# A change to a kernel

A Trainium2 kernel in Tile for eight cores. Each change is traced through the code before it is run; then its result is given, and at the end why.

## The inputs

From the reference program:

~~~python
kernel_name = 'mk_macaron_d2_jaxref_r4_cdb059'
~~~

The reference program's inputs, by name, type and shape, before any split over the cores:

~~~text
L0_attn_emb: bfloat16 [8, 512, 256]
L0_attn_W1: bfloat16 [256, 256]
L0_attn_W2: bfloat16 [256, 256]
L0_attn_W3: bfloat16 [256, 256]
L0_attn_Wo: bfloat16 [256, 256]
L0_ffn_gate_w: bfloat16 [2, 256]
L0_ffn_w1: bfloat16 [2, 256, 1024]
L0_ffn_b1: bfloat16 [2, 1024]
L0_ffn_w2: bfloat16 [2, 1024, 256]
L0_ffn_b2: bfloat16 [2, 256]
L0_ffn_sw1: bfloat16 [256, 1024]
L0_ffn_sb1: bfloat16 [1024]
L0_ffn_sw2: bfloat16 [1024, 256]
L0_ffn_sb2: bfloat16 [256]
L1_attn_Wq: bfloat16 [256, 1024]
L1_attn_Wk: bfloat16 [256, 256]
L1_attn_Wv: bfloat16 [256, 256]
L1_attn_Wo: bfloat16 [1024, 256]
L1_ffn_w_gate: bfloat16 [704, 256]
L1_ffn_w_up: bfloat16 [704, 256]
L1_ffn_w_down: bfloat16 [256, 704]
~~~

## The kernel

This version passes the check below.

~~~python
import math
import numpy as np
import ml_dtypes
import concourse.bass as bass
import concourse.tile as tile
from concourse import mybir
BF = mybir.dt.bfloat16
F32 = mybir.dt.float32
U16 = mybir.dt.uint16
U32 = mybir.dt.uint32
I32 = mybir.dt.int32
ALU = mybir.AluOpType
ACTF = mybir.ActivationFunctionType
AX = mybir.AxisListType
ALL = ("core_a", "core_b", "hbm")
def input_shard_spec():
    return {
        "L0_attn_emb": (ALL, None, None),
        "L1_ffn_w_down": (ALL, None),
    }
def _consts():
    ident = np.eye(128, dtype=np.float32)
    r0 = np.zeros((128, 128), np.float32)
    for i in range(0, 128, 2):
        r0[i + 1, i] = -1.0
        r0[i, i + 1] = 1.0
    r1 = np.zeros((128, 128), np.float32)
    for h in range(0, 128, 64):
        for i in range(32):
            r1[h + i + 32, h + i] = -1.0
            r1[h + i, h + i + 32] = 1.0
    mats = np.concatenate([ident, r0, r1], axis=1).astype(ml_dtypes.bfloat16)
    inv0 = (1.0 / 10000.0 ** (np.arange(0, 32, 2, dtype=np.float32) / np.float32(32))).astype(np.float32)
    t0 = (np.arange(64)[None, :] * 8 + np.arange(8)[:, None]).astype(np.float32)
    f0 = np.repeat(inv0, 2)[:, None, None] * t0[None]
    f0 = np.tile(f0.reshape(32, 512), (4, 1)).astype(np.float32)
    inv1 = (1.0 / 10000.0 ** (np.arange(0, 64, 2, dtype=np.float32) / np.float32(64))).astype(np.float32)
    f1 = np.concatenate([inv1, inv1])[:, None] * np.arange(512, dtype=np.float32)[None]
    f1 = np.tile(f1, (2, 1)).astype(np.float32)
    tabs = np.concatenate([np.cos(f0), np.sin(f0), np.cos(f1), np.sin(f1)], axis=1).astype(ml_dtypes.bfloat16)
    return mats, tabs
class K:
    pass
def kernel(tc: tile.TileContext, ins: dict, outs: list) -> None:
    nc = tc.nc
    from contextlib import ExitStack
    with ExitStack() as ctx:
        _build(ctx, tc, nc, ins, outs)
def _build(ctx, tc, nc, ins, outs):
    P = 128
    out = outs[0]
    cst = ctx.enter_context(tc.tile_pool(name="cst", bufs=1))
    wk = ctx.enter_context(tc.tile_pool(name="wk", bufs=2))
    sm = ctx.enter_context(tc.tile_pool(name="sm", bufs=4))
    ps = ctx.enter_context(tc.psum_pool(name="ps", bufs=1))
    def big():
        return ps.tile([P, 2, 512], F32, name="big", tag="big", bufs=2)
    def acc(tag="acc"):
        return ps.tile([P, 512], F32, name=tag, tag=tag, bufs=2)
    def trp(cols, tag="acc"):
        return ps.tile([P, cols], BF, name=tag + "t", tag=tag, bufs=2)
    mats_np, tabs_np = _consts()
    mats_d = nc.inline_tensor(mats_np, name="c_mats")
    tabs_d = nc.inline_tensor(tabs_np, name="c_tabs")
    pid = nc.sync.partition_id()
    blk = tc.block(schedule_with_timeline_sim=True)
    blk.__enter__()
    xb16 = cst.tile([P, 4, 256], BF, name="xb16")
    xv = ins["L0_attn_emb"][0, :, :].rearrange("(t p) e -> p t e", p=P)
    nc.sync.dma_start(xb16[:, 0:2, :], xv[:, 0:2, :])
    gw = cst.tile([P, 2, 256], BF, name="gw")
    nc.scalar.dma_start(gw[:], ins["L0_ffn_gate_w"][:, :].partition_broadcast(P))
    mats = cst.tile([P, 384], BF, name="mats")
    nc.scalar.dma_start(mats[:], mats_d[:, :])
    ident = mats[:, 0:128]
    nc.sync.dma_start(xb16[:, 2:4, :], xv[:, 2:4, :])
    bias_r = cst.tile([24, 128], BF, name="bias_r")
    nc.scalar.dma_start(bias_r[0:16, :], ins["L0_ffn_b1"][:, :].rearrange("e (j p) -> (e j) p", p=P))
    nc.scalar.dma_start(bias_r[16:24, :], ins["L0_ffn_sb1"][:].rearrange("(j p) -> j p", p=P))
    b2r = cst.tile([3, 256], BF, name="b2r")
    nc.scalar.dma_start(b2r[0:2, :], ins["L0_ffn_b2"][:, :])
    nc.scalar.dma_start(b2r[2:3, :], ins["L0_ffn_sb2"][:].rearrange("(o n) -> o n", o=1))
    w1 = []
    w2 = []
    for e in range(3):
        a = cst.tile([P, 2, 1024], BF, name=f"w1_{e}")
        b = cst.tile([P, 8, 256], BF, name=f"w2_{e}")
        src1 = ins["L0_ffn_sw1"][:, :] if e == 2 else ins["L0_ffn_w1"][e, :, :]
        src2 = ins["L0_ffn_sw2"][:, :] if e == 2 else ins["L0_ffn_w2"][e, :, :]
        w1.append((a, src1))
        w2.append((b, src2))
    for e in (2, 0, 1):
        nc.sync.dma_start(w1[e][0][:], w1[e][1].rearrange("(k p) n -> p k n", p=P))
        nc.sync.dma_start(w2[e][0][:], w2[e][1].rearrange("(j p) n -> p j n", p=P))
    w1 = [a for a, _ in w1]
    w2 = [a for a, _ in w2]
    gu_raw = cst.tile([88, 2, 256], BF, name="gu_raw")
    for i, nm in enumerate(("L1_ffn_w_gate", "L1_ffn_w_up")):
        v = ins[nm][:, :].rearrange("(b j) k -> j b k", j=16)
        for jj in range(2):
            nc.sync.dma_start(
                gu_raw[jj * 44 : (jj + 1) * 44, i, :], v[bass.ds(pid * 2 + jj, 1), :, :].rearrange("o b k -> (o b) k")
            )
    dn_raw = cst.tile([32, 704], BF, name="dn_raw")
    nc.sync.dma_start(dn_raw[:], ins["L1_ffn_w_down"][:, :])
    tabs = cst.tile([P, 4, 512], BF, name="tabs")
    nc.sync.dma_start(tabs[:], tabs_d[:, :].rearrange("p (a f) -> p a f", a=4))
    wa_raw = cst.tile([P, 4, 2, 256], BF, name="wa_raw")
    for i, nm in enumerate(("L0_attn_W1", "L0_attn_W2", "L0_attn_W3", "L0_attn_Wo")):
        nc.sync.dma_start(wa_raw[:, i, :, :], ins[nm][:, :].rearrange("(m p) e -> p m e", p=P))
    wq_raw = cst.tile([P, 2, 1024], BF, name="wq_raw")
    nc.sync.dma_start(wq_raw[:], ins["L1_attn_Wq"][:, :].rearrange("(k p) n -> p k n", p=P))
    wkv = cst.tile([P, 2, 2, 256], BF, name="wkv")
    nc.sync.dma_start(wkv[:, :, 0, :], ins["L1_attn_Wk"][:, :].rearrange("(k p) n -> p k n", p=P))
    nc.sync.dma_start(wkv[:, :, 1, :], ins["L1_attn_Wv"][:, :].rearrange("(k p) n -> p k n", p=P))
    wo1 = cst.tile([P, 8, 256], BF, name="wo1")
    nc.sync.dma_start(wo1[:], ins["L1_attn_Wo"][:, :].rearrange("(c p) n -> p c n", p=P))
    X = [cst.tile([P, 256], F32, name=f"X{t}") for t in range(4)]
    mhalf = cst.tile([P, 2], F32, name="mhalf")
    nc.gpsimd.memset(mhalf[:], -0.5)
    ones = cst.tile([P, 128], BF, name="ones")
    nc.vector.memset(ones[:], 1.0)
    gd = cst.tile([P, 256], F32, name="gd")
    nc.vector.tensor_sub(gd[:], gw[:, 1, :], gw[:, 0, :])
    bt = trp(32)
    nc.tensor.transpose(bt[:, 0:24], bias_r[:], ident[0:24, 0:24])
    bias = cst.tile([P, 24], F32, name="bias")
    nc.vector.tensor_copy(bias[:], bt[:, 0:24])
    wq = cst.tile([P, 2, 1024], BF, name="wq")
    wo_pm = cst.tile([P, 2, 256], BF, name="wo_pm")
    def ln_stats(src):
        st = sm.tile([P, 6], F32, name="st")
        nc.vector.bn_stats(st[:], src)
        mv = sm.tile([P, 2], F32, name="mv")
        nc.vector.bn_aggr(mv[:], st[:])
        ve = sm.tile([P, 1], F32, name="ve")
        nc.gpsimd.tensor_scalar(ve[:], mv[:, 1:2], 1e-5, None, ALU.add)
        rs = sm.tile([P, 1], F32, name="rs")
        nc.gpsimd.tensor_tensor(rs[:], ve[:], mhalf[:, 0:1], ALU.pow)
        return mv, rs
    def normed(src, dst, mv, rs, act=False):
        if act:
            nb = sm.tile([P, 1], F32, name="nb")
            nc.vector.scalar_tensor_tensor(nb[:], mv[:, 0:1], -1.0, rs[:], ALU.mult, ALU.mult)
            nc.scalar.activation(dst, src, ACTF.Identity, bias=nb[:], scale=rs[:])
            return
        nc.vector.tensor_scalar(dst, src, mv[:, 0:1], rs[:], ALU.subtract, ALU.mult)
    flip = [0]
    def evac(dst, src):
        flip[0] ^= 1
        if flip[0]:
            nc.vector.tensor_copy(dst, src)
        else:
            nc.scalar.copy(dst, src)
    den = cst.tile([P, 96], F32, name="den")
    flags = cst.tile([P, 8, 2], BF, name="flags")
    def guard_send():
        lo = sm.tile([P, 96], F32, name="lo", bufs=1)
        nc.vector.tensor_scalar(lo[:], den[:], 1e-30, None, ALU.is_gt)
        ok = sm.tile([P, 96], BF, name="okb", bufs=1)
        nc.vector.scalar_tensor_tensor(ok[:], den[:], 1e30, lo[:], ALU.is_lt, ALU.mult)
        okm = sm.tile([P, 1], F32, name="okm", bufs=1)
        nc.vector.tensor_reduce(okm[:], ok[:], axis=AX.X, op=ALU.min)
        bad = sm.tile([P, 2], BF, name="bad", bufs=1)
        nc.vector.tensor_scalar(bad[:], okm[:].to_broadcast([P, 2]), -1.0, 1.0, ALU.mult, ALU.add)
        a = acc()
        nc.tensor.matmul(a[:, 0:2], lhsT=ones[:], rhs=bad[:], start=True, stop=True)
        fl = sm.tile([P, 2], BF, name="fl", bufs=1)
        nc.vector.tensor_copy(fl[:], a[:, 0:2])
        with tc.collective(replica_groups=[list(range(8))], shared_outs=[flags[:]], sems=1) as cc:
            (recv,) = cc.sems
            inc = cc.remote_dma_broadcast_einops(flags[:], fl[:], remote_sem=recv, repeat="R p f -> S p R f")
            cc.wait_inc(recv, inc, acquire=[flags[:]])
    def guard_value():
        m = sm.tile([1, 1], I32, name="anybad", bufs=1)
        nc.vector.tensor_reduce(m[:], flags[0:1, :, :], axis=AX.XY, op=ALU.max)
        return nc.values_load(m[0:1, 0:1], min_val=0, max_val=128)
    def true_max_exp(dst, lhsT, rhs, scale):
        sp = big()
        nc.tensor.matmul(sp[:, 0, :], lhsT=lhsT, rhs=rhs, start=True, stop=True)
        mx = sm.tile([P, 1], F32, name="mx")
        nc.vector.tensor_reduce(mx[:], sp[:, 0, :], axis=AX.X, op=ALU.max)
        nm = sm.tile([P, 1], F32, name="nm")
        nc.vector.tensor_scalar(nm[:], mx[:], -scale, None, ALU.mult)
        e = wk.tile([P, 512], BF, name="esafe", tag="A")
        nc.scalar.activation(e[:], sp[:, 0, :], ACTF.Exp, bias=nm[:], scale=scale)
        tp = trp(512)
        for kt in range(4):
            nc.tensor.transpose(tp[:, kt * 128 : (kt + 1) * 128], e[:, kt * 128 : (kt + 1) * 128], ident)
        nc.scalar.copy(dst, tp[:].rearrange("p (k q) -> p k q", k=4))
    def ffn0_prep(tiles, hold, first):
        nt = len(tiles)
        xT = wk.tile([P, 3, 2, nt * 128], BF, name=f"xT{nt}")
        hold.append(xT)
        src = [xb16[:, t, :] if first else X[t][:] for t in tiles]
        lns = [ln_stats(s) for s in src]
        yield 1.5
        for q in range(nt):
            mv, rs = lns[q]
            xn = wk.tile([P, 3, 256], BF, name="xn3")
            junk = wk.tile([P, 256], F32, name="junk", bufs=1)
            g = sm.tile([P, 1], F32, name="g")
            nc.vector.scalar_tensor_tensor(
                junk[:], src[q], mv[:, 0:1], gd[:], ALU.subtract, ALU.mult, accum_out=g[:]
            )
            m1 = sm.tile([P, 1], F32, name="m1")
            nc.vector.tensor_scalar(m1[:], g[:], 0.0, None, ALU.is_gt)
            normed(src[q], xn[:, 2, :], mv, rs)
            nc.vector.tensor_scalar(xn[:, 1, :], xn[:, 2, :], m1[:], None, ALU.mult)
            nc.vector.tensor_sub(xn[:, 0, :], xn[:, 2, :], xn[:, 1, :])
            yield 1.0
            tp = trp(768, "fa" if first else "acc")
            for e in (2, 1, 0):
                for k in range(2):
                    nc.tensor.transpose(
                        tp[:, (e * 2 + k) * 128 : (e * 2 + k + 1) * 128], xn[:, e, k * 128 : (k + 1) * 128], ident
                    )
            tv = tp[:].rearrange("p (e k t) -> p e k t", e=3, k=2)
            nc.scalar.copy(xT[:, 2, :, q * 128 : (q + 1) * 128], tv[:, 2, :, :])
            nc.vector.tensor_copy(xT[:, 0:2, :, q * 128 : (q + 1) * 128], tv[:, 0:2, :, :])
            yield 0.5
    def ffn0_main(tiles, hold, first, dve):
        xT = hold[0]
        nt = len(tiles)
        ac = acc("fa" if first else "acc")
        nc.tensor.matmul(
            ac[:, 0 : nt * 256],
            lhsT=ones[0:3, :],
            rhs=b2r[:, :].unsqueeze(1).to_broadcast([3, nt, 256]),
            start=True,
            stop=False,
        )
        todo = []
        def second(item):
            n, e, j, hT = item
            for q in range(nt):
                nc.tensor.matmul(
                    ac[:, q * 256 : (q + 1) * 256],
                    lhsT=hT[:, q * 128 : (q + 1) * 128],
                    rhs=w2[e][:, j, :],
                    start=False,
                    stop=(n == 23 and q == nt - 1),
                )
        n = 0
        for e in (2, 0, 1):
            for jp in range(4):
                hp = big()
                for ji in range(2):
                    j = jp * 2 + ji
                    for k in range(2):
                        nc.tensor.matmul(
                            hp[:, ji, 0 : nt * 128],
                            lhsT=w1[e][:, k, j * 128 : (j + 1) * 128],
                            rhs=xT[:, e, k, :],
                            start=(k == 0),
                            stop=(k == 1),
                        )
                    hT = wk.tile([P, nt * 128], BF, name=f"hT{nt}", bufs=6)
                    bc = bias[:, e * 8 + j : e * 8 + j + 1]
                    if n % dve != dve - 1:
                        nc.scalar.activation(hT[:], hp[:, ji, 0 : nt * 128], ACTF.Relu, bias=bc)
                    else:
                        nc.vector.tensor_scalar(hT[:], hp[:, ji, 0 : nt * 128], bc, 0.0, ALU.add, ALU.max)
                    todo.append((n, e, j, hT))
                    n += 1
                    if len(todo) > (3 if nt == 2 else 4):
                        second(todo.pop(0))
                    yield 0.27 * nt
        while todo:
            second(todo.pop(0))
        yield 0.5
        for q in range(nt):
            t = tiles[q]
            src = xb16[:, t, :] if first else X[t][:]
            nc.vector.scalar_tensor_tensor(X[t][:], ac[:, q * 256 : (q + 1) * 256], 0.5, src, ALU.mult, ALU.add)
        yield 0.5
    waT = cst.tile([P, 3, 2, 256], BF, name="waT")
    woT = cst.tile([P, 2, 256], BF, name="woT")
    def attn0_weights():
        for m in range(2):
            nc.gpsimd.tensor_copy(
                wo_pm[:, m, :].rearrange("p (q s) -> p q s", q=8),
                wa_raw[:, 3, m, :].rearrange("p (s q) -> p q s", q=8),
            )
        for k in range(2):
            for cp in range(2):
                nc.gpsimd.tensor_copy(
                    wq[:, k, cp * 512 : (cp + 1) * 512].rearrange("p (g e d) -> p g e d", g=4, e=2),
                    wq_raw[:, k, cp * 512 : (cp + 1) * 512].rearrange("p (e g d) -> p g e d", e=2, g=4),
                )
        for i in range(3):
            tp = trp(512, "acc")
            for m in range(2):
                for k in range(2):
                    nc.tensor.transpose(
                        tp[:, k * 256 + m * 128 : k * 256 + (m + 1) * 128],
                        wa_raw[:, i, m, k * 128 : (k + 1) * 128],
                        ident,
                    )
            evac(waT[:, i, :, :], tp[:].rearrange("p (k n) -> p k n", k=2))
            yield 2.0
        tp = trp(512, "acc")
        for m in range(2):
            for kc in range(2):
                nc.tensor.transpose(
                    tp[:, kc * 256 + m * 128 : kc * 256 + (m + 1) * 128],
                    wo_pm[:, m, kc * 128 : (kc + 1) * 128],
                    ident,
                )
        evac(woT[:], tp[:].rearrange("p (k n) -> p k n", k=2))
        yield 0.5
    o0 = cst.tile([P, 4, 256], BF, name="o0")
    def attn0(t, safe=False):
        xT = wk.tile([P, 2, 128], BF, name="xTa")
        mv, rs = ln_stats(X[t][:])
        yield 1.5
        xn = wk.tile([P, 256], BF, name="xn1")
        normed(X[t][:], xn[:], mv, rs)
        tp = trp(256)
        for k in range(2):
            nc.tensor.transpose(tp[:, k * 128 : (k + 1) * 128], xn[:, k * 128 : (k + 1) * 128], ident)
        nc.vector.tensor_copy(xT[:], tp[:].rearrange("p (k t) -> p k t", k=2))
        yield 0.8
        qk = acc()
        for pb in range(8):
            for k in range(2):
                for w in range(2):
                    for g in range(2):
                        r = 32 * (2 * w + g)
                        nc.tensor.matmul(
                            qk[r : r + 32, pb * 64 : (pb + 1) * 64],
                            lhsT=waT[:, w, k, pb * 32 : (pb + 1) * 32],
                            rhs=xT[:, k, g * 64 : (g + 1) * 64],
                            start=(k == 0),
                            stop=(k == 1),
                            tile_position=(0, r),
                        )
        qkb = wk.tile([P, 512], BF, name="qkb", tag="qkb", bufs=2)
        nc.scalar.copy(qkb[:], qk[:])
        A = wk.tile([P, 512], BF, name="A0", tag="A")
        B = wk.tile([P, 512], BF, name="B0", tag="B")
        nc.vector.tensor_mul(A[:], qkb[:], tabs[:, 0, :])
        nc.vector.tensor_mul(B[:], qkb[:], tabs[:, 1, :])
        yield 1.5
        vp = acc()
        for g in range(2):
            for o in range(2):
                for k in range(2):
                    nc.tensor.matmul(
                        vp[64 * o : 64 * o + 64, g * 128 : (g + 1) * 128],
                        lhsT=xT[:, k, g * 64 : (g + 1) * 64],
                        rhs=waT[:, 2, k, :].rearrange("p (kt o d) -> p o kt d", o=2, d=32)[:, o, :, :],
                        start=(k == 0),
                        stop=(k == 1),
                    )
        v0 = wk.tile([P, 2, 4, 33], BF, name="v0")
        nc.gpsimd.memset(v0[:], 1.0)
        nc.vector.tensor_copy(v0[:, :, :, 0:32], vp[:, 0:256].rearrange("p (g kt d) -> p g kt d", g=2, kt=4))
        yield 0.5
        rp = big()
        for w in range(2):
            m = slice(64 * w, 64 * w + 64)
            nc.tensor.matmul(rp[0:64, w, :], lhsT=ident[:, m], rhs=A[:], start=True, stop=False)
            nc.tensor.matmul(
                rp[0:64, w, :], lhsT=mats[:, 128 + 64 * w : 192 + 64 * w], rhs=B[:], start=False, stop=True
            )
        qkT = wk.tile([64, 2, 512], BF, name="qkT0", bufs=2)
        nc.scalar.copy(
            qkT[:, 0, :].rearrange("p (u b s) -> p b u s", u=2, b=8),
            rp[0:64, 0, :].rearrange("p (b u s) -> p b u s", b=8, u=2),
        )
        nc.vector.tensor_copy(qkT[:, 1, :], rp[0:64, 1, :])
        yield 1.5
        ex = wk.tile([P, 4, 2, 512], BF, name="ex", tag="ex")
        for g in range(2 if safe else 0):
            for c in range(4):
                true_max_exp(
                    ex[:, :, g, c * 128 : (c + 1) * 128],
                    qkT[32 * g : 32 * g + 32, 0, c * 128 : (c + 1) * 128],
                    qkT[32 * g : 32 * g + 32, 1, :],
                    1.0 / math.sqrt(8.0),
                )
        for kt in range(0 if safe else 4):
            sp = big()
            for g in range(2):
                nc.tensor.matmul(
                    sp[:, g, :],
                    lhsT=qkT[32 * g : 32 * g + 32, 1, kt * 128 : (kt + 1) * 128],
                    rhs=qkT[32 * g : 32 * g + 32, 0, :],
                    start=True,
                    stop=True,
                )
            nc.scalar.activation(ex[:, kt, :, :], sp[:], ACTF.Exp, scale=1.0 / math.sqrt(8.0))
            yield 0.9
        yield 0.5
        ac = acc()
        for g in range(2):
            for c in range(4):
                for kt in range(4):
                    nc.tensor.matmul(
                        ac[:, (c * 2 + g) * 33 : (c * 2 + g + 1) * 33],
                        lhsT=ex[:, kt, g, c * 128 : (c + 1) * 128],
                        rhs=v0[:, g, kt, :],
                        start=(kt == 0),
                        stop=(kt == 3),
                    )
        a = ac[:, 0:264].rearrange("p (c g d) -> p c g d", c=4, g=2)
        rd = den[:, t * 8 : t * 8 + 8].rearrange("p (c g d) -> p c g d", c=4, d=1)
        nc.vector.reciprocal(rd, a[:, :, :, 32:33])
        nc.vector.tensor_mul(
            o0[:, :, t * 64 : t * 64 + 64].rearrange("p c (g d) -> p c g d", g=2),
            a[:, :, :, 0:32],
            rd.to_broadcast([P, 4, 2, 32]),
        )
        yield 1.5
    def attn0_out(u):
        for st in range(2):
            t = u * 2 + st
            f = acc()
            for kc in range(2):
                nc.tensor.matmul(
                    f[:, 0:256],
                    lhsT=woT[:, kc, st * 128 : (st + 1) * 128],
                    rhs=o0[:, u * 2 + kc, :],
                    start=(kc == 0),
                    stop=(kc == 1),
                )
            nc.vector.tensor_add(X[t][:], X[t][:], f[:, 0:256])
        yield 1.0
    def quant_w(dst, src, rows, nb):
        n = nb * 16
        am = sm.tile([P, 44], F32, name="am_w", bufs=2)
        nc.vector.tensor_reduce(am[0:rows, 0:nb], src, axis=AX.X, op=ALU.max, apply_absolute_value=True)
        sc = sm.tile([P, 44], F32, name="sc_w", bufs=2)
        nc.vector.tensor_scalar(sc[0:rows, 0:nb], am[0:rows, 0:nb], 1.0 / 6.0, 1e-12, ALU.mult, ALU.max)
        iv = sm.tile([P, 44], F32, name="iv_w", bufs=2)
        nc.vector.reciprocal(iv[0:rows, 0:nb], sc[0:rows, 0:nb])
        nc.vector.tensor_scalar(iv[0:rows, 0:nb], iv[0:rows, 0:nb], 1.0 - 2.0**-22, None, ALU.mult)
        v = wk.tile([P, 704], F32, name="v_w", bufs=1)
        C = wk.tile([P, 704], F32, name="C_w", bufs=1)
        vv = v[0:rows, 0:n].rearrange("p (b j) -> p b j", j=16)
        cv = C[0:rows, 0:n].rearrange("p (b j) -> p b j", j=16)
        nc.vector.tensor_mul(vv, src, iv[0:rows, 0:nb].unsqueeze(2).to_broadcast([rows, nb, 16]))
        nc.vector.tensor_scalar(
            C[0:rows, 0:n].bitcast(U32), v[0:rows, 0:n].bitcast(U32), 0x7F800000, 0x00400000, ALU.bitwise_and, ALU.bitwise_or
        )
        nc.vector.tensor_scalar(C[0:rows, 0:n], C[0:rows, 0:n], 2.0**22, 1.5 * 2.0**22, ALU.mult, ALU.max)
        nc.vector.tensor_add(v[0:rows, 0:n], v[0:rows, 0:n], C[0:rows, 0:n])
        nc.vector.tensor_sub(v[0:rows, 0:n], v[0:rows, 0:n], C[0:rows, 0:n])
        nc.vector.tensor_mul(dst, vv, sc[0:rows, 0:nb].unsqueeze(2).to_broadcast([rows, nb, 16]))
        yield 3.0
    def quant_a(dst, src, nb):
        n = nb * 16
        am = sm.tile([P, 44], F32, name="am")
        nc.vector.tensor_reduce(
            am[:, 0:nb], src.rearrange("p j b -> p b j"), axis=AX.X, op=ALU.max, apply_absolute_value=True
        )
        w = n / 1600
        yield 2 * w
        sc = sm.tile([P, 44], F32, name="sc")
        nc.vector.tensor_scalar(sc[:, 0:nb], am[:, 0:nb], 1.0 / 6.0, 1e-12, ALU.mult, ALU.max)
        i16 = sm.tile([P, 44], BF, name="i16")
        with nc.allow_low_precision("bf16 reciprocal of the block scale"):
            nc.vector.reciprocal(i16[:, 0:nb], sc[:, 0:nb])
        s16 = sm.tile([P, 44], BF, name="s16")
        nc.gpsimd.tensor_copy(s16[:, 0:nb], sc[:, 0:nb])
        yield 0.5
        v = wk.tile([P, 704], BF, name="v_a")
        C = wk.tile([P, 704], BF, name="C_a")
        r = wk.tile([P, 704], BF, name="r_a")
        def jb(x):
            return x[:, 0:n].rearrange("p (j b) -> p j b", j=16)
        def bc(x):
            return x[:, 0:nb].unsqueeze(1).to_broadcast([P, 16, nb])
        nc.vector.tensor_mul(jb(v), src, bc(i16))
        yield 0.13 + w
        nc.vector.tensor_scalar(C[:, 0:n].bitcast(U16), v[:, 0:n].bitcast(U16), 0x7F80, 0x0040, ALU.bitwise_and, ALU.bitwise_or)
        yield 0.13 + w / 2
        nc.vector.tensor_scalar(C[:, 0:n], C[:, 0:n], 64.0, 96.0, ALU.mult, ALU.max)
        yield 0.13 + w / 2
        nc.vector.tensor_add(r[:, 0:n], v[:, 0:n], C[:, 0:n])
        yield 0.13 + w
        nc.vector.tensor_sub(r[:, 0:n], r[:, 0:n], C[:, 0:n])
        yield 0.13 + w
        nc.vector.tensor_mul(dst, jb(r), bc(s16))
        yield 0.2 + w
    NG = 544
    mine = cst.tile([P, NG], BF, name="mine")
    G = cst.tile([P, 8, NG], BF, name="G")
    def fp4_weights():
        nc.gpsimd.memset(mine[:], 0.0)
        guq = cst.tile([88, 2, 256], BF, name="guq")
        for i in range(2):
            yield from quant_w(
                guq[:, i, :].rearrange("p (j b) -> p b j", j=16),
                gu_raw[:, i, :].rearrange("p (b j) -> p b j", j=16),
                88,
                16,
            )
        dnq = cst.tile([32, 704], BF, name="dnq")
        yield from quant_w(
            dnq[:, :].rearrange("p (j b) -> p b j", j=16),
            dn_raw[:, :].rearrange("p (b j) -> p b j", j=16),
            32,
            44,
        )
        tp = trp(544, "fa")
        for i in range(2):
            for k in range(2):
                o = i * 176 + k * 88
                nc.tensor.transpose(tp[:, o : o + 88], guq[:, i, k * 128 : (k + 1) * 128], ident[0:88, 0:88])
        for c in range(6):
            o = 352 + c * 32
            f = min(c * 128, 576)
            nc.tensor.transpose(tp[:, o : o + 32], dnq[:, f : f + 128], ident[0:32, 0:32])
        nc.vector.tensor_copy(mine[:, 0:512], tp[:, 0:512])
        nc.vector.tensor_copy(mine[64:128, 512:544], tp[64:128, 512:544])
        with tc.collective(replica_groups=[list(range(8))], shared_outs=[G[:]], sems=1) as cc:
            (recv,) = cc.sems
            inc = cc.remote_dma_broadcast_einops(G[:], mine[:], remote_sem=recv, repeat="R p f -> S p R f")
            cc.wait_inc(recv, inc, acquire=[G[:]])
        yield 1.0
    def ffn1(t, dst, act=True):
        mv, rs = ln_stats(X[t][:])
        yield 1.5
        xn = wk.tile([P, 256], BF, name="xn4", tag="xn1")
        normed(
            X[t][:].rearrange("p (b j) -> p b j", j=16), xn[:].rearrange("p (j b) -> p b j", j=16), mv, rs, act
        )
        yield 0.4
        xq = wk.tile([P, 256], BF, name="xq")
        yield from quant_a(xq[:].rearrange("p (j b) -> p j b", j=16), xn[:].rearrange("p (j b) -> p j b", j=16), 16)
        tp = trp(256, "fa")
        for k in range(2):
            nc.tensor.transpose(tp[:, k * 128 : (k + 1) * 128], xq[:, k * 128 : (k + 1) * 128], ident)
        xqT = wk.tile([P, 2, 128], BF, name="xqT")
        nc.scalar.copy(xqT[:], tp[:].rearrange("p (k t) -> p k t", k=2))
        yield 0.9
        h = wk.tile([P, 2, 352], BF, name="h1")
        def gate_up(hv, i):
            a = acc("fa")
            for k in range(2):
                nc.tensor.matmul(
                    a[:, 0:352],
                    lhsT=xqT[:, k, :],
                    rhs=G[:, hv * 4 : hv * 4 + 4, i * 176 + k * 88 : i * 176 + (k + 1) * 88],
                    start=(k == 0),
                    stop=(k == 1),
                )
            return a
        for hv in range(2):
            ga = gate_up(hv, 0)
            ua = gate_up(hv, 1)
            yield 0.5
            th = wk.tile([P, 352], BF, name="th")
            nc.scalar.activation(th[:], ga[:, 0:352], ACTF.Tanh, scale=0.5)
            if act:
                ub = wk.tile([P, 352], BF, name="ub")
                nc.scalar.copy(ub[:], ua[:, 0:352])
            yield 0.6
            s = wk.tile([P, 352], BF, name="sg")
            nc.vector.scalar_tensor_tensor(s[:], th[:], 1.0, ga[:, 0:352], ALU.add, ALU.mult)
            yield 0.5
            nc.vector.tensor_mul(h[:, hv, :], s[:], ub[:] if act else ua[:, 0:352])
            yield 0.2
        yield 0.4
        hq = wk.tile([P, 704], BF, name="hq")
        yield from quant_a(hq[:].rearrange("p (j b) -> p j b", j=16), h[:].rearrange("p a (j b) -> p (a j) b", j=8), 44)
        tp = trp(768, "fa")
        for c in range(6):
            f = min(c * 128, 576)
            nc.tensor.transpose(tp[:, c * 128 : (c + 1) * 128], hq[:, f : f + 128], ident)
        hT = wk.tile([P, 6, 128], BF, name="hqT")
        nc.scalar.copy(hT[:], tp[:].rearrange("p (c t) -> p c t", c=6))
        yield 1.2
        a = acc("fa")
        for c in range(6):
            nc.tensor.matmul(
                a[:, 0:256],
                lhsT=hT[:, c, :],
                rhs=G[:, :, 352 + c * 32 : 352 + (c + 1) * 32],
                start=(c == 0),
                stop=(c == 5),
            )
        yield 0.9
        nc.vector.scalar_tensor_tensor(dst, a[:, 0:256], 0.25, X[t][:], ALU.mult, ALU.add)
        yield 0.5
    xT1 = cst.tile([P, 2, 512], BF, name="xT1")
    qT = cst.tile([P, 8, 512], BF, name="qT")
    kT = cst.tile([P, 2, 512], BF, name="kT")
    v1 = cst.tile([P, 4, 4, 65], BF, name="v1")
    def attn1_pre(hf):
        if hf == 0:
            nc.gpsimd.memset(v1[:], 1.0)
        ts = slice(hf * 256, hf * 256 + 256)
        lns = [ln_stats(X[2 * hf + q][:]) for q in range(2)]
        yield 1.5
        for q in range(2):
            t = 2 * hf + q
            mv, rs = lns[q]
            xn = wk.tile([P, 256], BF, name="xn1")
            normed(X[t][:], xn[:], mv, rs, True)
            tp = trp(256)
            for k in range(2):
                nc.tensor.transpose(tp[:, k * 128 : (k + 1) * 128], xn[:, k * 128 : (k + 1) * 128], ident)
            nc.scalar.copy(xT1[:, :, t * 128 : (t + 1) * 128], tp[:].rearrange("p (k t) -> p k t", k=2))
            yield 0.8
        todo = []
        def second(item):
            m0, nm, A, B = item
            for h in range(0, nm, 2):
                rp = acc()
                nc.tensor.matmul(rp[:], lhsT=ident, rhs=A[:, h : h + 2, :], start=True, stop=False)
                nc.tensor.matmul(rp[:], lhsT=mats[:, 256:384], rhs=B[:, h : h + 2, :], start=False, stop=True)
                dst = kT[:, :, ts] if m0 < 0 else qT[:, m0 + h : m0 + h + 2, ts]
                nc.scalar.copy(dst, rp[:].rearrange("p (m t) -> p m t", m=2))
        for m0, nm in ((-2, 2), (0, 4), (4, 4)):
            qp = big()
            qv = qp[:].rearrange("p a (m t) -> p (a m) t", m=2)
            for m in range(nm):
                for k in range(2):
                    lt = wkv[:, k, 0, m * 128 : (m + 1) * 128] if m0 < 0 else wq[:, k, (m0 + m) * 128 : (m0 + m + 1) * 128]
                    nc.tensor.matmul(qv[:, m, :], lhsT=lt, rhs=xT1[:, k, ts], start=(k == 0), stop=(k == 1))
            qb = wk.tile([P, 4, 256], BF, name="qb", tag="qb", bufs=1)
            nc.scalar.copy(qb[:, 0:nm, :], qv[:, 0:nm, :])
            A = wk.tile([P, 4, 256], BF, name="A1", tag="A")
            B = wk.tile([P, 4, 256], BF, name="B1", tag="B")
            nc.vector.tensor_mul(A[:, 0:nm, :], qb[:, 0:nm, :], tabs[:, 2, ts].unsqueeze(1).to_broadcast([P, nm, 256]))
            nc.vector.tensor_mul(B[:, 0:nm, :], qb[:, 0:nm, :], tabs[:, 3, ts].unsqueeze(1).to_broadcast([P, nm, 256]))
            todo.append((m0, nm, A, B))
            if m0 < 0:
                for q in range(2):
                    t = 2 * hf + q
                    vp = acc()
                    for k in range(2):
                        nc.tensor.matmul(
                            vp[:, 0:256],
                            lhsT=xT1[:, k, t * 128 : (t + 1) * 128],
                            rhs=wkv[:, k, 1, :],
                            start=(k == 0),
                            stop=(k == 1),
                        )
                    nc.scalar.copy(v1[:, t, :, 0:64], vp[:, 0:256].rearrange("p (c d) -> p c d", c=4))
            yield 1.0
            if len(todo) > 1:
                second(todo.pop(0))
            yield 1.0
        while todo:
            second(todo.pop(0))
        yield 1.0
    def attn1(qts, ready, safe=False):
        o = {}
        def av(unit, e):
            qt, cp, ex = unit
            if cp == 0 and e == 0:
                o[qt] = wk.tile([P, 1024], BF, name="o1")
            c = 2 * cp + e
            ac = acc()
            for g in range(4):
                for kt in range(4):
                    nc.tensor.matmul(
                        ac[:, g * 65 : (g + 1) * 65],
                        lhsT=ex[:, kt, e, g * 128 : (g + 1) * 128],
                        rhs=v1[:, kt, c, :],
                        start=(kt == 0),
                        stop=(kt == 3),
                    )
            a = ac[:, 0:260].rearrange("p (g d) -> p g d", g=4)
            s0 = 32 + qt * 16 + c * 4
            rd = den[:, s0 : s0 + 4].unsqueeze(2)
            nc.vector.reciprocal(rd, a[:, :, 64:65])
            nc.vector.tensor_mul(
                o[qt][:, c * 256 : (c + 1) * 256].rearrange("p (g d) -> p g d", g=4),
                a[:, :, 0:64],
                rd.to_broadcast([P, 4, 64]),
            )
        def finish(qt):
            tp = trp(1024)
            for c in range(8):
                nc.tensor.transpose(tp[:, c * 128 : (c + 1) * 128], o[qt][:, c * 128 : (c + 1) * 128], ident)
            oT = wk.tile([P, 8, 128], BF, name="oT", bufs=1)
            nc.vector.tensor_copy(oT[:], tp[:].rearrange("p (c t) -> p c t", c=8))
            yield 0.9
            f = acc()
            for c in range(8):
                nc.tensor.matmul(f[:, 0:256], lhsT=oT[:, c, :], rhs=wo1[:, c, :], start=(c == 0), stop=(c == 7))
            nc.vector.tensor_add(X[qt][:], X[qt][:], f[:, 0:256])
            ready.add(("attn1", qt))
        prev = None
        for qt in qts:
            for cp in range(2):
                ex = wk.tile([P, 4, 2, 512], BF, name="ex1", tag="ex")
                if safe:
                    for e in range(2):
                        for g in range(4):
                            true_max_exp(
                                ex[:, :, e, g * 128 : (g + 1) * 128],
                                qT[64 * e : 64 * e + 64, cp * 4 + g, qt * 128 : (qt + 1) * 128],
                                kT[64 * e : 64 * e + 64, cp, :],
                                0.125,
                            )
                for kt in range(4):
                    while not safe and kt == 2 and "k1" not in ready:
                        yield 0.2
                    if not safe:
                        sp = big()
                        for e in range(2):
                            nc.tensor.matmul(
                                sp[:, e, :],
                                lhsT=kT[64 * e : 64 * e + 64, cp, kt * 128 : (kt + 1) * 128],
                                rhs=qT[64 * e : 64 * e + 64, cp * 4 : cp * 4 + 4, qt * 128 : (qt + 1) * 128],
                                start=True,
                                stop=True,
                            )
                        nc.scalar.activation(ex[:, kt, :, :], sp[:], ACTF.Exp, scale=0.125)
                        yield 0.9
                    if prev is not None and kt in (1, 2):
                        av(prev, kt - 1)
                        yield 0.3
                if prev is not None and prev[1] == 1:
                    yield from finish(prev[0])
                prev = (qt, cp, ex)
        av(prev, 0)
        av(prev, 1)
        yield 0.8
        yield from finish(prev[0])
        yield 0.5
    done = set()
    def run(*gens):
        live = [[0.0, i, g] for i, g in enumerate(gens)]
        while live:
            it = min(live, key=lambda x: (x[0], x[1]))
            try:
                it[0] += next(it[2])
            except StopIteration:
                live.remove(it)
    def task(name, gen, *after):
        while not all(a in done for a in after):
            yield 0.2
        yield from gen
        done.add(name)
    def send(t):
        every = cst.tile([P, 8, 256], BF, name="every", tag="every", bufs=2)
        with tc.collective(replica_groups=[list(range(8))], shared_outs=[every[:]], sems=1) as cc:
            (recv,) = cc.sems
            inc = cc.remote_dma_broadcast_einops(every[:], Y[t][:], remote_sem=recv, repeat="R p f -> S p R f")
            cc.wait_inc(recv, inc, acquire=[every[:]])
        nc.sync.dma_start(out[:, t * 128 : (t + 1) * 128, :].rearrange("r p f -> p r f"), every[:])
        yield 0.5
    Y = [cst.tile([P, 256], BF, name=f"Y{t}") for t in range(4)]
    def lazy(f, *a):
        yield from f(*a)
    def once(f):
        f()
        yield 0.5
    def network():
        ca = [[0, 1], [2], [3]]
        cb = [[0], [1], [2], [3]]
        ha = [[] for _ in ca]
        hb = [[] for _ in cb]
        tasks = []
        for i, c in enumerate(ca):
            tasks.append(task(f"p{i}", ffn0_prep(c, ha[i], True), *([f"p{i - 1}"] if i else [])))
        for i, c in enumerate(ca):
            tasks.append(
                task(f"f{i}", lazy(ffn0_main, c, ha[i], True, 2 if i else 4), f"p{i}", *([f"f{i - 1}"] if i else []))
            )
        tasks.append(task("wa", attn0_weights(), "p2"))
        tasks.append(task("wf", fp4_weights(), "wa"))
        for t in range(4):
            tasks.append(task(f"a{t}", attn0(t), f"f{max(t - 1, 0)}", "wa"))
        tasks.append(task("u0", attn0_out(0), "a0", "a1", "a2", "a3"))
        tasks.append(task("u1", attn0_out(1), "u0"))
        for i, c in enumerate(cb):
            tasks.append(task(f"q{i}", ffn0_prep(c, hb[i], False), "u0" if c[0] < 2 else "u1"))
        for i, c in enumerate(cb):
            tasks.append(
                task(f"g{i}", lazy(ffn0_main, c, hb[i], False, 4), f"q{i}", *([f"g{i - 1}"] if i else []))
            )
        for t in range(4):
            tasks.append(task(f"h{t}", ffn1(t, X[t][:]), f"g{t}"))
        tasks.append(task("k0", attn1_pre(0), "h0", "h1"))
        tasks.append(task("k1", attn1_pre(1), "h2", "h3"))
        tasks.append(task("at", attn1(range(4), done), "k0"))
        for t in range(4):
            tasks.append(task(f"y{t}", ffn1(t, Y[t][:], t > 0), ("attn1", t)))
            if t == 3:
                tasks.append(task("gs", once(guard_send), "s2"))
            tasks.append(task(f"s{t}", send(t), f"y{t}", *(["gs"] if t == 3 else [])))
        run(*tasks)
    network()
    blk.__exit__(None, None, None)
    anybad = guard_value()
    with tc.If(anybad != 0):
        hold = [[], [], [], []]
        chain = []
        halves = ([0, 1], [2, 3])
        for i, c in enumerate(halves):
            chain += [ffn0_prep(c, hold[i], True), lazy(ffn0_main, c, hold[i], True, 2)]
        chain += [attn0(t, True) for t in range(4)] + [attn0_out(0), attn0_out(1)]
        for i, c in enumerate(halves):
            chain += [ffn0_prep(c, hold[2 + i], False), lazy(ffn0_main, c, hold[2 + i], False, 2)]
        chain += [ffn1(t, X[t][:]) for t in range(4)]
        chain += [attn1_pre(0), attn1_pre(1)]
        for t in range(4):
            chain += [attn1([t], set(), True), ffn1(t, Y[t][:]), send(t)]
        for g in chain:
            run(g)
~~~

## The check

Each version is built for the chip and then run in the instruction-level simulator with its race detector on. The run must end, and the outputs must be finite and agree with the reference within bounds. A version can fail by a data race, a semaphore race, a deadlock, NaN or inf, wrong values, a read of memory that it has not written, or a refusal by the build. The simulator fills memory that was never written with NaN and refuses most reads of bytes that still belong to an earlier tile. Tile gives a tile its slot at its first write; tiles of one tag take their slots in the order in which the code first writes them, while other ready work may be reordered; a deadlock over slots is found when the kernel is built.

## Change 1, to the kernel above

~~~diff
--- before.py
+++ after.py
@@ -52,19 +52,29 @@
     cst = ctx.enter_context(tc.tile_pool(name="cst", bufs=1))
     wk = ctx.enter_context(tc.tile_pool(name="wk", bufs=2))
     sm = ctx.enter_context(tc.tile_pool(name="sm", bufs=4))
-    ps = ctx.enter_context(tc.psum_pool(name="ps", bufs=1))
+    psum = {}
+    def psum_phase(name):
+        if "cm" in psum:
+            psum["cm"].__exit__(None, None, None)
+        psum["cm"] = tc.psum_pool(name=name, bufs=1, reuse_waits="tile")
+        psum["pool"] = psum["cm"].__enter__()
+        psum["first"] = name == "psA"
     def big():
-        return ps.tile([P, 2, 512], F32, name="big", tag="big", bufs=2)
+        return psum["pool"].tile([P, 2, 512], F32, name="big", tag="big", bufs=2)
+    def bank(tag, cols=512, dtype=F32):
+        bufs = {"sb": 3, "hp": 2, "ac": 1, "acc": 2, "fa": 2}[tag]
+        return psum["pool"].tile([P, cols], dtype, name=tag, tag=tag, bufs=bufs)
     def acc(tag="acc"):
-        return ps.tile([P, 512], F32, name=tag, tag=tag, bufs=2)
+        return bank(tag)
     def trp(cols, tag="acc"):
-        return ps.tile([P, cols], BF, name=tag + "t", tag=tag, bufs=2)
+        return bank(tag, cols, BF)
     mats_np, tabs_np = _consts()
     mats_d = nc.inline_tensor(mats_np, name="c_mats")
     tabs_d = nc.inline_tensor(tabs_np, name="c_tabs")
     pid = nc.sync.partition_id()
     blk = tc.block(schedule_with_timeline_sim=True)
     blk.__enter__()
+    psum_phase("psA")
     xb16 = cst.tile([P, 4, 256], BF, name="xb16")
     xv = ins["L0_attn_emb"][0, :, :].rearrange("(t p) e -> p t e", p=P)
     nc.sync.dma_start(xb16[:, 0:2, :], xv[:, 0:2, :])
@@ -176,14 +186,14 @@
         nc.vector.tensor_reduce(m[:], flags[0:1, :, :], axis=AX.XY, op=ALU.max)
         return nc.values_load(m[0:1, 0:1], min_val=0, max_val=128)
     def true_max_exp(dst, lhsT, rhs, scale):
-        sp = big()
-        nc.tensor.matmul(sp[:, 0, :], lhsT=lhsT, rhs=rhs, start=True, stop=True)
+        sp = acc("sb") if psum["first"] else acc("fa")
+        nc.tensor.matmul(sp[:], lhsT=lhsT, rhs=rhs, start=True, stop=True)
         mx = sm.tile([P, 1], F32, name="mx")
-        nc.vector.tensor_reduce(mx[:], sp[:, 0, :], axis=AX.X, op=ALU.max)
+        nc.vector.tensor_reduce(mx[:], sp[:], axis=AX.X, op=ALU.max)
         nm = sm.tile([P, 1], F32, name="nm")
         nc.vector.tensor_scalar(nm[:], mx[:], -scale, None, ALU.mult)
         e = wk.tile([P, 512], BF, name="esafe", tag="A")
-        nc.scalar.activation(e[:], sp[:, 0, :], ACTF.Exp, bias=nm[:], scale=scale)
+        nc.scalar.activation(e[:], sp[:], ACTF.Exp, bias=nm[:], scale=scale)
         tp = trp(512)
         for kt in range(4):
             nc.tensor.transpose(tp[:, kt * 128 : (kt + 1) * 128], e[:, kt * 128 : (kt + 1) * 128], ident)
@@ -209,7 +219,7 @@
             nc.vector.tensor_scalar(xn[:, 1, :], xn[:, 2, :], m1[:], None, ALU.mult)
             nc.vector.tensor_sub(xn[:, 0, :], xn[:, 2, :], xn[:, 1, :])
             yield 1.0
-            tp = trp(768, "fa" if first else "acc")
+            tp = trp(768, "acc")
             for e in (2, 1, 0):
                 for k in range(2):
                     nc.tensor.transpose(
@@ -222,7 +232,7 @@
     def ffn0_main(tiles, hold, first, dve):
         xT = hold[0]
         nt = len(tiles)
-        ac = acc("fa" if first else "acc")
+        ac = acc("ac" if psum["first"] else "acc")
         nc.tensor.matmul(
             ac[:, 0 : nt * 256],
             lhsT=ones[0:3, :],
@@ -241,31 +251,30 @@
                     start=False,
                     stop=(n == 23 and q == nt - 1),
                 )
-        n = 0
-        for e in (2, 0, 1):
-            for jp in range(4):
-                hp = big()
-                for ji in range(2):
-                    j = jp * 2 + ji
-                    for k in range(2):
-                        nc.tensor.matmul(
-                            hp[:, ji, 0 : nt * 128],
-                            lhsT=w1[e][:, k, j * 128 : (j + 1) * 128],
-                            rhs=xT[:, e, k, :],
-                            start=(k == 0),
-                            stop=(k == 1),
-                        )
-                    hT = wk.tile([P, nt * 128], BF, name=f"hT{nt}", bufs=6)
-                    bc = bias[:, e * 8 + j : e * 8 + j + 1]
-                    if n % dve != dve - 1:
-                        nc.scalar.activation(hT[:], hp[:, ji, 0 : nt * 128], ACTF.Relu, bias=bc)
-                    else:
-                        nc.vector.tensor_scalar(hT[:], hp[:, ji, 0 : nt * 128], bc, 0.0, ALU.add, ALU.max)
-                    todo.append((n, e, j, hT))
-                    n += 1
-                    if len(todo) > (3 if nt == 2 else 4):
-                        second(todo.pop(0))
-                    yield 0.27 * nt
+        w = nt * 128
+        for n in range(24):
+            e, j = (2, 0, 1)[n // 8], n % 8
+            if n % (4 // nt) == 0:
+                hp = bank("hp")[:] if psum["first"] else big()[:, 0, :]
+            o = n % (4 // nt) * w
+            for k in range(2):
+                nc.tensor.matmul(
+                    hp[:, o : o + w],
+                    lhsT=w1[e][:, k, j * 128 : (j + 1) * 128],
+                    rhs=xT[:, e, k, :],
+                    start=(k == 0),
+                    stop=(k == 1),
+                )
+            hT = wk.tile([P, w], BF, name=f"hT{nt}", bufs=6)
+            bc = bias[:, e * 8 + j : e * 8 + j + 1]
+            if n % dve != dve - 1:
+                nc.scalar.activation(hT[:], hp[:, o : o + w], ACTF.Relu, bias=bc)
+            else:
+                nc.vector.tensor_scalar(hT[:], hp[:, o : o + w], bc, 0.0, ALU.add, ALU.max)
+            todo.append((n, e, j, hT))
+            if len(todo) > (3 if nt == 2 else 5):
+                second(todo.pop(0))
+            yield 0.27 * nt
         while todo:
             second(todo.pop(0))
         yield 0.5
@@ -357,19 +366,19 @@
         nc.gpsimd.memset(v0[:], 1.0)
         nc.vector.tensor_copy(v0[:, :, :, 0:32], vp[:, 0:256].rearrange("p (g kt d) -> p g kt d", g=2, kt=4))
         yield 0.5
-        rp = big()
+        rp = [acc("sb"), acc("sb")]
         for w in range(2):
             m = slice(64 * w, 64 * w + 64)
-            nc.tensor.matmul(rp[0:64, w, :], lhsT=ident[:, m], rhs=A[:], start=True, stop=False)
+            nc.tensor.matmul(rp[w][0:64, :], lhsT=ident[:, m], rhs=A[:], start=True, stop=False)
             nc.tensor.matmul(
-                rp[0:64, w, :], lhsT=mats[:, 128 + 64 * w : 192 + 64 * w], rhs=B[:], start=False, stop=True
+                rp[w][0:64, :], lhsT=mats[:, 128 + 64 * w : 192 + 64 * w], rhs=B[:], start=False, stop=True
             )
         qkT = wk.tile([64, 2, 512], BF, name="qkT0", bufs=2)
         nc.scalar.copy(
             qkT[:, 0, :].rearrange("p (u b s) -> p b u s", u=2, b=8),
-            rp[0:64, 0, :].rearrange("p (b u s) -> p b u s", b=8, u=2),
+            rp[0][0:64, :].rearrange("p (b u s) -> p b u s", b=8, u=2),
         )
-        nc.vector.tensor_copy(qkT[:, 1, :], rp[0:64, 1, :])
+        nc.vector.tensor_copy(qkT[:, 1, :], rp[1][0:64, :])
         yield 1.5
         ex = wk.tile([P, 4, 2, 512], BF, name="ex", tag="ex")
         for g in range(2 if safe else 0):
@@ -381,17 +390,17 @@
                     1.0 / math.sqrt(8.0),
                 )
         for kt in range(0 if safe else 4):
-            sp = big()
             for g in range(2):
+                sp = acc("sb")
                 nc.tensor.matmul(
-                    sp[:, g, :],
+                    sp[:],
                     lhsT=qkT[32 * g : 32 * g + 32, 1, kt * 128 : (kt + 1) * 128],
                     rhs=qkT[32 * g : 32 * g + 32, 0, :],
                     start=True,
                     stop=True,
                 )
-            nc.scalar.activation(ex[:, kt, :, :], sp[:], ACTF.Exp, scale=1.0 / math.sqrt(8.0))
-            yield 0.9
+                nc.scalar.activation(ex[:, kt, g, :], sp[:], ACTF.Exp, scale=1.0 / math.sqrt(8.0))
+                yield 0.5
         yield 0.5
         ac = acc()
         for g in range(2):
@@ -504,7 +513,7 @@
             32,
             44,
         )
-        tp = trp(544, "fa")
+        tp = trp(544, "acc")
         for i in range(2):
             for k in range(2):
                 o = i * 176 + k * 88
@@ -734,6 +743,9 @@
                 it[0] += next(it[2])
             except StopIteration:
                 live.remove(it)
+    def chain(*gens):
+        for g in gens:
+            yield from g
     def task(name, gen, *after):
         while not all(a in done for a in after):
             yield 0.2
@@ -766,13 +778,16 @@
                 task(f"f{i}", lazy(ffn0_main, c, ha[i], True, 2 if i else 4), f"p{i}", *([f"f{i - 1}"] if i else []))
             )
         tasks.append(task("wa", attn0_weights(), "p2"))
-        tasks.append(task("wf", fp4_weights(), "wa"))
+        tasks.append(task("wf", fp4_weights(), "f1"))
         for t in range(4):
             tasks.append(task(f"a{t}", attn0(t), f"f{max(t - 1, 0)}", "wa"))
         tasks.append(task("u0", attn0_out(0), "a0", "a1", "a2", "a3"))
         tasks.append(task("u1", attn0_out(1), "u0"))
+        run(*tasks)
+        tasks = []
+        psum_phase("psB")
         for i, c in enumerate(cb):
-            tasks.append(task(f"q{i}", ffn0_prep(c, hb[i], False), "u0" if c[0] < 2 else "u1"))
+            tasks.append(task(f"q{i}", ffn0_prep(c, hb[i], False), "u0" if c[0] < 2 else "u1", *([f"g{i - 2}"] if i > 1 else [])))
         for i, c in enumerate(cb):
             tasks.append(
                 task(f"g{i}", lazy(ffn0_main, c, hb[i], False, 4), f"q{i}", *([f"g{i - 1}"] if i else []))
@@ -789,20 +804,21 @@
             tasks.append(task(f"s{t}", send(t), f"y{t}", *(["gs"] if t == 3 else [])))
         run(*tasks)
     network()
+    psum["cm"].__exit__(None, None, None)
+    del psum["cm"]
     blk.__exit__(None, None, None)
     anybad = guard_value()
     with tc.If(anybad != 0):
         hold = [[], [], [], []]
-        chain = []
         halves = ([0, 1], [2, 3])
+        psum_phase("psA")
         for i, c in enumerate(halves):
-            chain += [ffn0_prep(c, hold[i], True), lazy(ffn0_main, c, hold[i], True, 2)]
-        chain += [attn0(t, True) for t in range(4)] + [attn0_out(0), attn0_out(1)]
+            run(chain(ffn0_prep(c, hold[i], True), lazy(ffn0_main, c, hold[i], True, 2)))
+        run(chain(*[attn0(t, True) for t in range(4)], attn0_out(0), attn0_out(1)))
+        psum_phase("psB")
         for i, c in enumerate(halves):
-            chain += [ffn0_prep(c, hold[2 + i], False), lazy(ffn0_main, c, hold[2 + i], False, 2)]
-        chain += [ffn1(t, X[t][:]) for t in range(4)]
-        chain += [attn1_pre(0), attn1_pre(1)]
+            run(chain(ffn0_prep(c, hold[2 + i], False), lazy(ffn0_main, c, hold[2 + i], False, 2)))
+        run(chain(*[ffn1(t, X[t][:]) for t in range(4)], attn1_pre(0), attn1_pre(1)))
         for t in range(4):
-            chain += [attn1([t], set(), True), ffn1(t, Y[t][:]), send(t)]
-        for g in chain:
-            run(g)
+            run(chain(attn1([t], set(), True), ffn1(t, Y[t][:]), send(t)))
+        psum["cm"].__exit__(None, None, None)
~~~

### Trace

1. Hunks in order.
   - Pools: one `ps` pool becomes `psA` then `psB`, each opened by `psum_phase` with `reuse_waits="tile"`. `bank` gives bufs `{"sb": 3, "hp": 2, "ac": 1, "acc": 2, "fa": 2}`.
   - `true_max_exp`: score tile moves from `big` to `sb` or `fa`.
   - `ffn0_prep`: `tp` always uses `acc`.
   - `ffn0_main`: accumulator uses `ac` or `acc`; the loop is flattened to 24 trips; `hp` packs several trips into one bank; the `todo` limit for `nt == 1` goes from 4 to 5.
   - `attn0`: `rp` becomes two `sb` tiles; the score tile is one `sb` bank per `g`.
   - `fp4_weights`: `tp` moves from `fa` to `acc`.
   - Generator helper `chain`; `wf` follows `f1`; `run` is split at the phase change; `q2`, `q3` also wait for `g0`, `g1`.
   - Fallback branch: `run(chain(...))` with both phases.

2. PSUM space. Every tile is at most one bank except `big`, `[P, 2, 512]` F32 = 4096 bytes = two banks. `psA` uses `sb` 3 + `hp` 2 + `ac` 1 + `acc` 2 = 8. `psB` uses `big` 2×2 + `acc` 2 + `fa` 2 = 8. The Trainium skill's PSUM page gives 8 banks of 2 KiB, so both fit exactly, provided no stray tag appears. In `psA` the users are `bt` (`acc`), `ffn0_prep` (`acc`), `ffn0_main` (`ac`, `hp`), `attn0_weights`, `attn0`, `attn0_out` and `fp4_weights` (`acc`, `sb`). In `psB` they are `ffn0_prep`, `ffn0_main` (`big`, `acc`), `ffn1` (`fa`), `attn1_pre`, `attn1` and `guard_send`. No `fa` or `big` remains in `psA`, no `sb`, `hp` or `ac` in `psB`. The generators read `psum["first"]` only when they run, inside the right phase.

3. Phase control. First call: `"cm"` is absent, so no exit. Second call: exits `psA`, enters `psB`. After `network()`, an exit and `del psum["cm"]`; the branch's first call therefore does not exit twice, and its last line closes `psB`. Does a generator cross the boundary with a live tile? The first `run(*tasks)` loops until every generator stops; its tasks p, f, wa, wf, a, u depend only on one another. No tile handle survives. Whether `reuse_waits="tile"` is accepted, and how its waits are built, is outside the printed lines.

4. Indices of the flattened loop. For `nt = 2`: `w = 256`, a new `hp` when `n % 2 == 0`, `o` = 0 or 256; the end is 512. For `nt = 1`: `w = 128`, a new `hp` at n = 0, 4, ..., 20, `o` = 0, 128, 256, 384. At n = 0, (e, j) = (2, 0); at n = 11, (0, 3); at n = 23, (1, 7). This is the old order. `second` still stops at n = 23. `big()[:, 0, :]` is a `[P, 512]` view, so the same slices hold.

5. Do several groups in one `hp` bank disturb each other? Each trip issues `start=(k == 0)` then `stop=(k == 1)`. The first clears the written-bits of the whole bank, but earlier chunks are closed, and the Trainium skill's PSUM page says only bits are cleared, not data. Chunk n−1 is only read afterwards, never added to. No sum is lost.

6. Could PE write chunk n while ScalarE reads chunk n−1 of the same bank? Before, the two halves for `ji` lay in different banks; now this pair is real. Tile orders any same-bank pair of two engines within one tensor, and both accesses are to the one `hp` tile. The chain is read n−1, matmul n, read n; with `dve = 4` the VectorE read at n = 3 follows matmul 3, which follows ScalarE's read 2. Reader against reader is thereby ordered too. The cost is time only.

7. `hT` slots with the longer queue. `bufs=6`, `nt = 1`: trips 0 to 4 append five, trip 5 appends the sixth, then `len(todo) > 5` pops item 0. Trip 6 writes into the slot of item 0, whose reader `second` was issued in trip 5. A middle trip n = 15 needs the slot of 9, read in trip 14. After trip 23 five items drain. Six live tiles in six slots: exact, no cycle. For two-tile calls the limit stays 3.

8. Holds on one-buffer and two-buffer tags. `ac` has one buffer and is kept through a whole `ffn0_main`; `f1` and `f2` wait for the previous `f`, whose last read precedes the next bias matmul. `hp` is used by one `f` at a time. Each `acc` user in `psA` allocates, fills and reads between two yields, so two slots suffice. In `psB`, `ac` holds one `acc` slot and short users rotate through the other. A `psB` `hp` now spans four yields while `attn1_pre` may take `big`; slots come from a free pool, so the other `big` slot serves the short users, and hp's own later matmuls need nothing from them.

9. `attn0`. `rp = [acc("sb"), acc("sb")]` takes two of three slots, both read before the next yield. The scores write `sp[:]` and Exp fills `ex[:, kt, g, :]`; 4×2 trips cover all eight blocks that the value matmul reads. Row tiles at partitions 0 and 32 write different tiles; a slot reused later was read by Exp first. Does a third `ex` (two buffers) precede the reads of the first? Estimated yields put a0's value matmul about 10 units after `f0`, and a2 starts after `f1`, roughly 7 later, with its first Exp near 13. The order is safe with margin; a3 comes later still.

10. Other moved order. `wf` after `f1` reads `gu_raw` and `dn_raw`, loaded by DMA, and writes `G` before `ffn1`, since `psA`'s run completes it. `tp` of 544 bf16 columns is 1088 bytes. `q2` waits `g0`, so the third `xT1` first write follows the reads of the first; the added waits have no loop because g0 and g1 do not need q2 or q3.

11. Fallback. `chain` is now a function and the old list of that name is gone. `true_max_exp` takes `sb` in `psA` and `fa` in `psB`, each released after Exp; the full `[P, 512]` is written before `tensor_reduce`. The two-half calls use `nt = 2` slices from step 4.

12. Weighing. No read precedes its writer and no slot cycle appears. The riskiest access is the packed `hp` bank, PE writing beside a ScalarE read, closed by same-tensor bank ordering; the handover from `psA` banks to `psB` rests on the builder's reuse waits. The forecast is a pass, with that handover the residual doubt.

Verdict before the run: it passes the check (chance of passing: 79 in 100).

### Result

The version passed the check.

## Why change 1 passed

A near version deadlocked:

~~~text
concourse.bass_interp.DeadlockException: Deadlock detected!
Tile xT1_1513 (needed by I-1592, InstTensorCopy from kernel.py::229) is waiting for a slot of tag 'xT1' (without tag= or offset=, a tile's tag is its name) of pool 'wk' (bufs=2); all of that tag's slots are held by xT1_1495, xT1_1504.
Tile acc_1603 (needed by I-1604, InstMatmult from kernel.py::236) is waiting for a slot of tag 'acc' (without tag= or offset=, a tile's tag is its name) of pool 'psB' (bufs=2); all of that tag's slots are held by acc_1585, acc_1594.
[cut]
~~~

From that version to this one:

~~~diff
--- before.py
+++ after.py
@@ -73,7 +73,7 @@
     tabs_d = nc.inline_tensor(tabs_np, name="c_tabs")
     pid = nc.sync.partition_id()
-    psum_phase("psA")
     blk = tc.block(schedule_with_timeline_sim=True)
     blk.__enter__()
+    psum_phase("psA")
     xb16 = cst.tile([P, 4, 256], BF, name="xb16")
     xv = ins["L0_attn_emb"][0, :, :].rearrange("(t p) e -> p t e", p=P)
@@ -788,5 +788,5 @@
         psum_phase("psB")
         for i, c in enumerate(cb):
-            tasks.append(task(f"q{i}", ffn0_prep(c, hb[i], False), "u0" if c[0] < 2 else "u1"))
+            tasks.append(task(f"q{i}", ffn0_prep(c, hb[i], False), "u0" if c[0] < 2 else "u1", *([f"g{i - 2}"] if i > 1 else [])))
         for i, c in enumerate(cb):
             tasks.append(
~~~

The easiest break was the handover to `psB`. The split calls `run(*tasks)` again with every clock at 0.0 and `u0`, `u1` already in `done`. Without the added dependency, all four `ffn0_prep` tasks start together: each yields 1.5 and 1.0, so all four reach `trp(768, "acc")` at 2.5, before `q0` ends and `g0` writes its `acc` accumulator.

`xT{nt}` with `nt` = 1 is tag `xT1` in `wk`, two slots. The near run's message shows the cycle: `acc_1603` waits for slots held by `acc_1585` and `acc_1594`, while I-1592 waits for an `xT1` slot held by `xT1_1495` and `xT1_1504`. Lines 229 and 236 are `ffn0_prep`'s first copy into `xT` and `ffn0_main`'s bias matmul. By the order of first writes, the waiting tiles are `q2`'s `xT1` and `g0`'s accumulator; the holders are the inputs of `g0` and `g1` and the transposes of `q2` and `q3`. `g0` must finish reading its `xT1` before `q2`'s transposes can be evacuated, and they must be evacuated before `g0`'s accumulator can take an `acc` slot, without which `g0` cannot finish.

`*([f"g{i - 2}"] if i > 1 else [])` makes `q2` wait for `g0` and `q3` for `g1`. The diff also moves `psum_phase("psA")` inside the block, but the printed lines of the message name only slots of `wk` and `psB`. The rule that the message illustrates is that a tag's slot frees only after its tile's last use, read or write.

In the kernel before change 1, `q2` waited for `u1`, which took 1.0 after `u0`. By the printed yields, counted from the end of `u0`, its transpose came near 3.5, after `g0`'s accumulator near 3.0 to 3.2.

On a chip. No chip run of this version is shown, and a pass in the simulator leaves that open.

The trace in hindsight. The forecast was right. Step 10 decided it: `q2` waits for `g0`, so "the third `xT1` first write follows the reads of the first". It did not name the `acc` half of the cycle, nor that the second `run` restarts the clocks with `u1` done, and step 12 ranked the packed `hp` bank above it.

Step 8 is false in "A `psB` `hp` now spans four yields": trips 0 to 3 share the bank and the last read precedes the fourth yield, so it spans three.

Step 3 left `reuse_waits="tile"` to unprinted builder code; the result settles that the build accepts it and that the handover passes in the simulator. Step 9 rested on yield estimates; no slot deadlock came of it.

To carry over. When one task run is split in two, recheck which dependencies are already met and restart at clock zero, and whether several producers can then take all slots of one tag while waiting for a second tag that only a later user of the first tag releases.
